# A change to a kernel

A Trainium2 kernel in Tile for eight cores. Each change is traced through the code before it is run; then its result is given, and at the end why.

## The inputs

From the reference program:

~~~python
kernel_name = 'mk_conv_seq_d1_conv_nchw512_10f044'
def setup_float32(seed: int = 0):
    np.random.seed(seed)
    _w = jnp.asarray
    def _rec_inputs():
        import jax
        import jax.numpy as jnp
        _gk = jax.random.key(0)
        x = 7.22e-05 + 1 * jax.random.normal(jax.random.fold_in(_gk, 1), (16, 512, 32, 32), jnp.float32)
        return x
    x = _rec_inputs()
    def _L0_conv_setup():
        import jax, jax.numpy as jnp
        import numpy as np
        NUM_HEADS = 4
        NUM_GROUPS = 8
        EPS = 1e-05
        key = jax.random.key(0)
        ks = jax.random.split(key, 4)
        b, c, h, w = (16, 512, 32, 32)
        x = jax.random.normal(ks[0], (b, c, h, w), dtype=jnp.float32)
        norm_gamma = jnp.ones((c,), dtype=jnp.float32)
        norm_beta = jnp.zeros((c,), dtype=jnp.float32)
        qkv_w = jax.random.normal(ks[1], (3 * c, c), dtype=jnp.float32) * c ** (-0.5)
        qkv_b = jnp.zeros((3 * c,), dtype=jnp.float32)
        proj_w = jax.random.normal(ks[2], (c, c), dtype=jnp.float32) * c ** (-0.5)
        proj_b = jnp.zeros((c,), dtype=jnp.float32)
        return {'x': x, 'norm_gamma': norm_gamma, 'norm_beta': norm_beta, 'qkv_w': qkv_w, 'qkv_b': qkv_b, 'proj_w': proj_w, 'proj_b': proj_b}
    _L0_conv_all = _L0_conv_setup()
    _L0_conv_in = {k: v for k, v in _L0_conv_all.items() if k in ('norm_gamma', 'norm_beta', 'qkv_w', 'qkv_b', 'proj_w', 'proj_b', )}
    del _L0_conv_all
    return {
        "x": x,
        "L0_conv_norm_gamma": _L0_conv_in["norm_gamma"],
        "L0_conv_norm_beta": _L0_conv_in["norm_beta"],
        "L0_conv_qkv_w": _L0_conv_in["qkv_w"],
        "L0_conv_qkv_b": _L0_conv_in["qkv_b"],
        "L0_conv_proj_w": _L0_conv_in["proj_w"],
        "L0_conv_proj_b": _L0_conv_in["proj_b"],
    }
def setup_inputs():
    return {k: jnp.asarray(v).astype(jnp.bfloat16) for k, v in setup_float32(0).items()}
~~~

## The kernel

This version passes the check below.

~~~python
from concourse import mybir, bass
from concourse.libnrt import PhysicalAddress, get_dma_mask_from_physical, logical_to_physical_core_id
from concourse.masks import make_identity
BF = mybir.dt.bfloat16
F32 = mybir.dt.float32
ALU = mybir.AluOpType
ACTF = mybir.ActivationFunctionType
AX = mybir.AxisListType
ENG = mybir.EngineType
CHUNKS = [(0, 0, 512), (0, 512, 512), (1, 0, 512), (1, 512, 256), (1, 768, 256)]
ROUNDS = [[0, 1], [2, 3, 4]]
SCALE = 128.0 ** -0.5
EPS = 1e-5
SAFE_LOGIT = 64.0
def input_shard_spec():
    return {"x": (("core_a", "core_b", "hbm"), None, None, None)}
def kernel(tc, ins, outs):
    nc = tc.nc
    x, out = ins["x"], outs[0]
    qkv_w, proj_w = ins["L0_conv_qkv_w"], ins["L0_conv_proj_w"]
    outv = out.rearrange("(r b) (g p) h w -> r b p g (h w)", r=8, p=128)
    xv = x.rearrange("b (g p) h w -> b p g (h w)", p=128)
    wv = qkv_w.rearrange("(t p) c -> p t c", p=128)
    pwv = proj_w.rearrange("(t p) c -> p t c", p=128)
    GRP = [list(range(8))]
    with (
        tc.sbuf_pool(name="const", bufs=1) as const,
        tc.sbuf_pool(name="acts", bufs=1) as acts,
        tc.sbuf_pool(name="small", bufs=2) as small,
        tc.sbuf_pool(name="work", bufs=2) as work,
        tc.psum_pool(name="ps", bufs=2) as ps,
    ):
        ph1_guard = tc.sbuf_pool(name="ph1", bufs=1)
        ph1 = ph1_guard.__enter__()
        xs = [acts.tile([128, 4, 1024], BF, name=f"x{b}") for b in range(2)]
        wraw = ph1.tile([128, 12, 512], BF, name="wraw")
        pwraw = ph1.tile([128, 4, 512], BF, name="pwraw")
        vecs = const.tile([24, 128], BF, name="vecs")
        for g in range(4):
            nc.sync.dma_start(out=xs[0][:, g], in_=xv[0][:, g])
        nc.scalar.dma_start(out=vecs[0:4], in_=ins["L0_conv_norm_gamma"].rearrange("(a p) -> a p", p=128))
        nc.scalar.dma_start(out=vecs[4:8], in_=ins["L0_conv_norm_beta"].rearrange("(a p) -> a p", p=128))
        nc.scalar.dma_start(out=vecs[8:20], in_=ins["L0_conv_qkv_b"].rearrange("(a p) -> a p", p=128))
        nc.scalar.dma_start(out=vecs[20:24], in_=ins["L0_conv_proj_b"].rearrange("(a p) -> a p", p=128))
        nc.sync.dma_start(out=wraw[:, 0:4], in_=wv[:, 0:4])
        nc.sync.dma_start(out=wraw[:, 4:8], in_=wv[:, 4:8])
        nc.sync.dma_start(out=wraw[:, 8:12], in_=wv[:, 8:12])
        for g in range(4):
            nc.sync.dma_start(out=xs[1][:, g], in_=xv[1][:, g])
        nc.sync.dma_start(out=pwraw[:], in_=pwv)
        ident = const.tile([128, 128], BF, name="ident")
        make_identity(nc, ident[:])
        ones = const.tile([128, 128], BF, name="ones")
        nc.gpsimd.memset(ones[:], 1.0)
        gmat = const.tile([128, 128], F32, name="gmat")
        nc.gpsimd.memset(gmat[:], 0.0)
        nc.gpsimd.memset(gmat[0:64, 0:64], 1.0 / 64)
        nc.gpsimd.memset(gmat[64:128, 64:128], 1.0 / 64)
        neghalf = const.tile([128, 4], F32, name="neghalf")
        nc.gpsimd.memset(neghalf[:], -0.5)
        vps = ps.tile([128, 24], BF, tag="t", bufs=1, name="vps")
        nc.tensor.transpose(vps[:], vecs[:], ident[0:24, 0:24])
        vcol = const.tile([128, 24], F32, name="vcol")
        nc.vector.tensor_copy(vcol[:], vps[:])
        def groupnorm(b):
            xb = xs[b]
            st = small.tile([128, 4, 2, 6], F32, name="st")
            mv = small.tile([128, 3, 4], F32, name="mv")
            for g in range(4):
                if b == 0 and g == 1:
                    junk = work.tile([128, 1024], BF, tag="on", bufs=3, name="junk")
                    nc.scalar.activation(junk[:], xb[:, g], ACTF.Copy, scale=1.0 / 1024, accum_out=mv[:, 0, g:g + 1])
                    junk = work.tile([128, 1024], BF, tag="on", bufs=3, name="junk")
                    nc.scalar.activation(junk[:], xb[:, g], ACTF.Square, scale=1.0 / 32, accum_out=mv[:, 1, g:g + 1])
                    continue
                for s in range(2):
                    nc.vector.bn_stats(st[:, g, s], xb[:, g, s * 512:(s + 1) * 512])
                nc.vector.bn_aggr(mv[:, 0:2, g], st[:, g].rearrange("p a b -> p (a b)"))
            nc.vector.tensor_tensor(mv[:, 2], mv[:, 0], mv[:, 0], ALU.mult)
            if b == 0:
                nc.vector.memset(mv[:, 2, 1:2], 0.0)
            gp = ps.tile([128, 3, 4], F32, tag="t", bufs=1, name="gp")
            nc.tensor.matmul(gp[:], gmat[:], mv[:], start=True, stop=True)
            gs = small.tile([128, 4], F32, name="gs")
            nc.vector.tensor_copy(gs[:], gp[:, 0])
            gv = small.tile([128, 4], F32, name="gv")
            nc.vector.tensor_tensor(gv[:], gs[:], gs[:], ALU.mult)
            nc.vector.tensor_tensor(gv[:], gp[:, 1], gv[:], ALU.subtract)
            nc.vector.scalar_tensor_tensor(gv[:], gp[:, 2], EPS, gv[:], ALU.add, ALU.add)
            rstd = small.tile([128, 4], F32, name="rstd")
            nc.scalar.activation(rstd[:], gv[:], ACTF.Sqrt)
            nc.vector.reciprocal(rstd[:], rstd[:])
            ab = small.tile([128, 2, 4], F32, name="ab")
            nc.vector.tensor_tensor(ab[:, 0], rstd[:], vcol[:, 0:4], ALU.mult)
            nc.vector.tensor_tensor(ab[:, 1], gs[:], ab[:, 0], ALU.mult)
            nc.vector.tensor_tensor(ab[:, 1], vcol[:, 4:8], ab[:, 1], ALU.subtract)
            xn = ph1.tile([128, 4, 1024], BF, name=f"xn{b}")
            for g in range(4):
                nc.vector.tensor_scalar(xn[:, g], xb[:, g], ab[:, 0, g:g + 1], ab[:, 1, g:g + 1], ALU.mult, ALU.add)
            return xn
        wT = const.tile([128, 4, 1536], BF, name="wT")
        pwT = const.tile([128, 4, 512], BF, name="pwT")
        def transpose_w(src, t0, nt, dst):
            for ct in range(4):
                tp = ps.tile([128, nt * 128], BF, tag="o", bufs=2, name="tp")
                for t in range(nt):
                    nc.tensor.transpose(tp[:, t * 128:(t + 1) * 128], src[:, t0 + t, ct * 128:(ct + 1) * 128], ident[:])
                nc.scalar.copy(dst[:, ct, t0 * 128:(t0 + nt) * 128], tp[:])
        qs, ks, vs, sc, safes = [], [], [], [], []
        def qk(b, xn):
            q = acts.tile([128, 4, 1024], BF, name=f"q{b}")
            k = acts.tile([128, 4, 1024], BF, name=f"k{b}")
            for o in range(8):
                dst = q if o < 4 else k
                pt = ps.tile([128, 2, 512], F32, tag="s2", bufs=2, name="pt")
                for n in range(2):
                    for ct in range(4):
                        nc.tensor.matmul(pt[:, n], wT[:, ct, o * 128:(o + 1) * 128], xn[:, ct, n * 512:(n + 1) * 512], start=ct == 0, stop=ct == 3)
                nc.scalar.activation(dst[:, o % 4], pt[:].rearrange("p a b -> p (a b)"), ACTF.Identity, bias=vcol[:, 8 + o:9 + o])
            return q, k
        def vproj(b, xn):
            v = acts.tile([128, 8, 4, 130], BF, name=f"v{b}")
            nc.gpsimd.memset(v[:, :, :, 128:130], 1.0)
            vs.append(v)
            for mp in range(4):
                pt = ps.tile([128, 2, 512], F32, tag="s2", bufs=2, name="vt")
                for i in range(2):
                    m = 2 * mp + i
                    for ct in range(4):
                        nc.tensor.matmul(pt[:, i], xn[:, ct, m * 128:(m + 1) * 128], wT[:, ct, 1024:1536], start=ct == 0, stop=ct == 3)
                nc.vector.tensor_copy(v[:, 2 * mp:2 * mp + 2, :, 0:128], pt[:].rearrange("p m (h d) -> p m h d", h=4))
                yield
        def guard(b, q, k):
            mx = small.tile([128, 2], F32, name="mx")
            for i, t in enumerate((q, k)):
                f0 = work.tile([128, 4, 1024], BF, tag="P", bufs=3, name="f0")
                nc.vector.tensor_tensor(f0[:], t[:], t[:], ALU.mult)
                f1 = work.tile([128, 4, 512], BF, tag="OT", name="f1")
                nc.vector.tensor_tensor(f1[:], f0[:, :, 0:512], f0[:, :, 512:1024], ALU.max)
                f3 = work.tile([128, 4, 256], BF, tag="f3", bufs=1, name="f3")
                nc.vector.tensor_tensor(f3[:], f1[:, :, 0:256], f1[:, :, 256:512], ALU.max)
                np_ = ps.tile([128, 2, 512], F32, tag="s2", bufs=2, name="np_")
                for j in range(2):
                    nc.tensor.matmul(np_[:, j], ones[:], f3[:, 2 * j:2 * j + 2].rearrange("p a b -> p (a b)"), start=True, stop=True)
                nc.vector.reduce_max(mx[:, i:i + 1], np_[:].rearrange("p a b -> p (a b)"), AX.X)
            pr = small.tile([128, 1], F32, name="pr")
            nc.vector.tensor_tensor(pr[:], mx[:, 0:1], mx[:, 1:2], ALU.mult)
            safe = const.tile([128, 1], F32, name=f"safe{b}")
            nc.vector.tensor_scalar(safe[:], pr[:], (SAFE_LOGIT / SCALE) ** 2, None, ALU.is_le)
            s = const.tile([128, 1], F32, name=f"sc{b}")
            nc.vector.tensor_scalar(s[:], safe[:], SCALE, None, ALU.mult)
            return safe, s
        cdef = dict(enumerate(CHUNKS))
        units = [(ci, h) for ci in range(len(CHUNKS)) for h in range(4)]
        P = {}
        O = {}
        outt = {}
        def s_step(u, j):
            ci, h = u
            b, n0, w = cdef[ci]
            if j == 0:
                P[u] = work.tile([128, 8, w], BF, tag="P", bufs=3, name="P")
            st = ps.tile([128, 2, 512], F32, tag="s2", bufs=2, name="s_ps")
            per = 1024 // w
            ms = range(j * per, (j + 1) * per)
            stv = st[:].rearrange("p a b -> p (a b)").rearrange("p (m w) -> p m w", w=w)
            for i, m in enumerate(ms):
                nc.tensor.matmul(stv[:, i], ks[b][:, h, m * 128:(m + 1) * 128], qs[b][:, h, n0:n0 + w], start=True, stop=True)
            nc.scalar.activation(P[u][:, j * per:(j + 1) * per], stv, ACTF.Exp, scale=sc[b][:, 0:1])
        def s_exact(u):
            ci, h = u
            b, n0, w = cdef[ci]
            P[u] = work.tile([128, 8, w], BF, tag="P", bufs=3, name="P")
            shift = work.tile([128, 2, w], BF, tag="f3", bufs=1, name="shift")
            for nb in range(w // 128):
                rows = ps.tile([128, 2, 512], F32, tag="s2", bufs=2, name="rows")
                for j in range(2):
                    nc.tensor.matmul(rows[:, j], qs[b][:, h, n0 + nb * 128:n0 + (nb + 1) * 128], ks[b][:, h, j * 512:(j + 1) * 512], start=True, stop=True)
                neg = small.tile([128, 2], F32, tag="neg", name="neg")
                nc.vector.reduce_max(neg[:, 0:1], rows[:].rearrange("p a b -> p (a b)"), AX.X)
                hi = small.tile([128, 1], BF, tag="hi", name="hi")
                nc.vector.tensor_scalar(hi[:], neg[:, 0:1], -1.0, None, ALU.mult)
                nc.vector.scalar_tensor_tensor(neg[:, 1:2], neg[:, 0:1], -1.0, hi[:], ALU.mult, ALU.subtract)
                nc.vector.tensor_copy(neg[:, 0:1], hi[:])
                for i in range(2):
                    nc.vector.tensor_scalar(shift[:, i, nb * 128:(nb + 1) * 128], ident[:], neg[:, i:i + 1], None, ALU.mult)
            for m in range(8):
                st = ps.tile([128, w], F32, tag="s2", bufs=2, name="sx_ps")
                nc.tensor.matmul(st[:], ks[b][:, h, m * 128:(m + 1) * 128], qs[b][:, h, n0:n0 + w], start=True, stop=False)
                nc.tensor.matmul(st[:], ones[:], shift[:, 0], start=False, stop=False)
                nc.tensor.matmul(st[:], ones[:], shift[:, 1], start=False, stop=True)
                nc.scalar.activation(P[u][:, m], st[:], ACTF.Exp, scale=SCALE)
        OT = {}
        def pv_steps(u):
            ci, h = u
            b, n0, w = cdef[ci]
            p = P[u]
            on = work.tile([128, w // 128, 128], BF, tag="on", bufs=3, name="on")
            k = min(2, w // 128)
            for g in range(w // 128 // k):
                op = ps.tile([128, k, 129], F32, tag="o", bufs=2, name="op")
                for i in range(k):
                    nb = k * g + i
                    for m in range(8):
                        nc.tensor.matmul(op[:, i], p[:, m, nb * 128:(nb + 1) * 128], vs[b][:, m, h, 0:129], start=m == 0, stop=m == 7)
                    if i == 0:
                        yield
                rec = small.tile([128, 2], F32, tag="rec", bufs=4, name="rec")
                nc.vector.reciprocal(rec[:, 0:k], op[:, :, 128])
                for i in range(k):
                    nc.vector.tensor_scalar(on[:, k * g + i], op[:, i, 0:128], rec[:, i:i + 1], None, ALU.mult)
                yield
            if h == 0:
                OT[ci] = work.tile([128, 4, w], BF, tag="OT", name="OT")
            tp = ps.tile([128, w], BF, tag="t", bufs=1, name="otp")
            for nb in range(w // 128):
                nc.tensor.transpose(tp[:, nb * 128:(nb + 1) * 128], on[:, nb], ident[:])
            nc.vector.tensor_copy(OT[ci][:, h], tp[:])
        def proj(ci):
            b, n0, w = cdef[ci]
            outt[ci] = work.tile([128, 4, w], BF, tag="outt", bufs=3, name="outt")
            for ot in range(4):
                pp = ps.tile([128, w], F32, tag="pp", bufs=1, name="pp")
                for h in range(4):
                    nc.tensor.matmul(pp[:], pwT[:, h, ot * 128:(ot + 1) * 128], OT[ci][:, h], start=h == 0, stop=h == 3)
                nc.vector.scalar_tensor_tensor(outt[ci][:, ot], pp[:], pb[:, ot:ot + 1], xs[b][:, ot, n0:n0 + w], ALU.add, ALU.add)
        xn0 = groupnorm(0)
        transpose_w(wraw, 0, 4, wT)
        transpose_w(wraw, 4, 4, wT)
        q, k = qk(0, xn0)
        qs.append(q); ks.append(k)
        xn1 = groupnorm(1)
        transpose_w(wraw, 8, 4, wT)
        for _ in vproj(0, xn0):
            pass
        q, k = qk(1, xn1)
        qs.append(q); ks.append(k)
        safe, sca = guard(0, qs[0], ks[0])
        sc.append(sca); safes.append(safe)
        transpose_w(pwraw, 0, 4, pwT)
        for j, _ in enumerate(vproj(1, xn1)):
            s_step(units[0], j)
        safe, sca = guard(1, qs[1], ks[1])
        sc.append(sca); safes.append(safe)
        unsafe = const.tile([1, 8], F32, name="unsafe")
        nc.vector.tensor_tensor(unsafe[:], safes[0][0:1, :].to_broadcast([1, 8]), safes[1][0:1, :].to_broadcast([1, 8]), ALU.mult)
        nc.vector.tensor_scalar(unsafe[:], unsafe[:], -1.0, 1.0, ALU.mult, ALU.add)
        flags = const.tile([1, 8, 8], F32, name="flags")
        with tc.collective(replica_groups=GRP, shared_outs=[flags[:]], sems=1, alternate_barrier_sems=True) as cc:
            inc = cc.remote_dma_broadcast_einops(flags[:], unsafe[:], remote_sem=cc.sems[0], repeat="R p f -> S p R f")
            cc.wait_inc(cc.sems[0], 16, acquire=[flags[:]])
        anyu = const.tile([1, 1], F32, name="anyu")
        nc.vector.reduce_max(anyu[:], flags[:].rearrange("p a b -> p (a b)"), AX.X)
        anyi = const.tile([1, 1], mybir.dt.int32, name="anyi")
        nc.vector.tensor_copy(anyi[:], anyu[:])
        vb = const.tile([128, 4], BF, name="vb")
        nc.vector.tensor_copy(vb[:], vcol[:, 16:20])
        pbp = ps.tile([128, 4], F32, tag="t", bufs=1, name="pbp")
        for ot in range(4):
            for ct in range(4):
                nc.tensor.matmul(pbp[:, ot:ot + 1], pwT[:, ct, ot * 128:(ot + 1) * 128], vb[:, ct:ct + 1], start=ct == 0, stop=ct == 3)
        pb = const.tile([128, 4], F32, name="pb")
        nc.vector.tensor_tensor(pb[:], pbp[:], vcol[:, 20:24], ALU.add)
        def attend(us, prev):
            for u in us:
                nj = CHUNKS[u[0]][2] * 8 // 1024
                gen = pv_steps(prev) if prev else iter(())
                for j in range(nj):
                    if u != units[0]:
                        s_step(u, j)
                    next(gen, None)
                for _ in gen:
                    pass
                if prev and prev[1] == 3:
                    proj(prev[0])
                prev = u
            return prev
        def exchange(cis, inbox):
            with tc.collective(replica_groups=GRP, shared_outs=[inbox[ci][:] for ci in cis], sems=len(cis), alternate_barrier_sems=True) as cc:
                for arm in tc.SwitchCoreId(engines=[ENG.Pool, ENG.SP]):
                    rank = arm.logical % 8
                    base = arm.logical - rank
                    phys = [logical_to_physical_core_id(base + r, arm.node_id_4) for r in range(8)]
                    tgt = PhysicalAddress.from_phys(phys[0], node_id=arm.node_id_4)
                    if rank == 0:
                        cc.wait_entry_barrier(synchronizes=[inbox[ci][:] for ci in cis])
                    for i, ci in enumerate(cis):
                        b, n0, w = CHUNKS[ci]
                        if rank:
                            cc.remote_dma(
                                inbox[ci][:, rank - 1], outt[ci][:], remote_sem=cc.sems[i], pid=tgt.pnc, routing_id=tgt.rid,
                                dma_engine_mask=get_dma_mask_from_physical(arm.pa.phys, tgt.phys),
                            )
                        else:
                            tot = sum(get_dma_mask_from_physical(phys[r], tgt.phys).bit_count() for r in range(1, 8))
                            cc.wait_inc(cc.sems[i], tot, acquire=[inbox[ci][:]])
                            nc.sync.dma_start(out=outv[0, b][:, :, n0:n0 + w], in_=outt[ci][:])
                            for r in range(1, 8):
                                nc.sync.dma_start(out=outv[r, b][:, :, n0:n0 + w], in_=inbox[ci][:, r - 1])
        ph1_guard.__exit__(None, None, None)
        with tc.sbuf_pool(name="inbox", bufs=1, reuse_waits="tile") as ibp:
            prev = attend([u for u in units if u[0] <= 2], None)
            box = [ibp.tile([128, 7, 4, 512], BF, name=f"box{i}") for i in range(2)]
            exchange([0, 1], box)
            prev = attend([u for u in units if u[0] > 2], prev)
            for _ in pv_steps(prev):
                pass
            proj(prev[0])
            boxes = {2: ibp.tile([128, 7, 4, 512], BF, tag="box0", name="box2")}
            b1 = ibp.tile([128, 2, 7, 4, 256], BF, tag="box1", name="box34")
            boxes[3], boxes[4] = b1[:, 0], b1[:, 1]
            exchange([2, 3, 4], boxes)
            redo = nc.values_load(anyi[0:1, 0:1], min_val=0, max_val=1)
            with tc.If(redo > 0):
                for b in range(2):
                    for n0 in range(0, 1024, 256):
                        ci = ("exact", b, n0)
                        cdef[ci] = (b, n0, 256)
                        for h in range(4):
                            s_exact((ci, h))
                            for _ in pv_steps((ci, h)):
                                pass
                        proj(ci)
                        every = ibp.tile([128, 8, 4, 256], BF, tag="box0", name="every")
                        with tc.collective(replica_groups=GRP, shared_outs=[every[:]], sems=1, alternate_barrier_sems=True) as cc:
                            cc.remote_dma_broadcast_einops(every[:], outt[ci][:], remote_sem=cc.sems[0], repeat="R p g f -> S p R g f")
                            cc.wait_inc(cc.sems[0], 16, acquire=[every[:]])
                        for r in range(8):
                            nc.sync.dma_start(out=outv[r, b][:, :, n0:n0 + 256], in_=every[:, r])
~~~

## The check

Each version is built for the chip and then run in the instruction-level simulator with its race detector on. The run must end, and the outputs must be finite and agree with the reference within bounds. A version can fail by a data race, a semaphore race, a deadlock, NaN or inf, wrong values, a read of memory that it has not written, or a refusal by the build. The simulator fills memory that was never written with NaN and refuses most reads of bytes that still belong to an earlier tile. Tile gives a tile its slot at its first write; tiles of one tag take their slots in the order in which the code first writes them, while other ready work may be reordered; a deadlock over slots is found when the kernel is built. The race detector takes semaphore waits and drains, with what follows from them, as order. Queue order serves between TensorE's matmuls and transposes, except in the row-tile case below; on another engine it does not order a compute instruction's write after an earlier compute instruction's read, whatever the distance. It also counts as data races, when nothing orders them, two engines on one PSUM bank and 32-partition quadrant, reads included; two matmuls from different row tiles of one tiling mode into one bank and quadrant; and two Pool instructions in which different Q7 cores both read or both write the same 16 partitions, the cores being counted from each operand's start partition. A wait on an engine's compute instruction covers its earlier compute instructions. Most reads of SBUF or PSUM bytes last written under another tensor's name are refused, padding included.

## Change 1, to the kernel above

~~~diff
--- before.py
+++ after.py
@@ -8,7 +8,8 @@
 AX = mybir.AxisListType
 ENG = mybir.EngineType
 CHUNKS = [(0, 0, 512), (0, 512, 512), (1, 0, 512), (1, 512, 256), (1, 768, 256)]
-ROUNDS = [[0, 1], [2, 3, 4]]
+PIECES = {0: [(0, 2), (2, 4)], 1: [(0, 2), (2, 4)], 2: [(0, 2), (2, 4)], 3: [(0, 4)], 4: [(0, 2), (2, 4)]}
+WARM = 60
 SCALE = 128.0 ** -0.5
 EPS = 1e-5
 SAFE_LOGIT = 64.0
@@ -56,8 +57,11 @@
         nc.gpsimd.memset(gmat[:], 0.0)
         nc.gpsimd.memset(gmat[0:64, 0:64], 1.0 / 64)
         nc.gpsimd.memset(gmat[64:128, 64:128], 1.0 / 64)
-        neghalf = const.tile([128, 4], F32, name="neghalf")
-        nc.gpsimd.memset(neghalf[:], -0.5)
+        warm = const.tile([128, 1], F32, name="warm")
+        nc.scalar.activation(warm[:], gmat[:, 0:1], ACTF.Sqrt)
+        wps = ps.tile([128, 128], F32, tag="pp", bufs=1, name="wps")
+        for i in range(WARM):
+            nc.tensor.matmul(wps[:], ones[:], ones[:], start=True, stop=True)
         vps = ps.tile([128, 24], BF, tag="t", bufs=1, name="vps")
         nc.tensor.transpose(vps[:], vecs[:], ident[0:24, 0:24])
         vcol = const.tile([128, 24], F32, name="vcol")
@@ -65,38 +69,36 @@
         def groupnorm(b):
             xb = xs[b]
             st = small.tile([128, 4, 2, 6], F32, name="st")
-            mv = small.tile([128, 3, 4], F32, name="mv")
+            mv = small.tile([128, 4, 2], F32, name="mv")
             for g in range(4):
                 if b == 0 and g == 1:
                     junk = work.tile([128, 1024], BF, tag="on", bufs=3, name="junk")
-                    nc.scalar.activation(junk[:], xb[:, g], ACTF.Copy, scale=1.0 / 1024, accum_out=mv[:, 0, g:g + 1])
+                    nc.scalar.activation(junk[:], xb[:, g], ACTF.Copy, scale=1.0 / 1024, accum_out=mv[:, g, 0:1])
                     junk = work.tile([128, 1024], BF, tag="on", bufs=3, name="junk")
-                    nc.scalar.activation(junk[:], xb[:, g], ACTF.Square, scale=1.0 / 32, accum_out=mv[:, 1, g:g + 1])
+                    nc.scalar.activation(junk[:], xb[:, g], ACTF.Square, scale=1.0 / 32, accum_out=mv[:, g, 1:2])
                     continue
                 for s in range(2):
                     nc.vector.bn_stats(st[:, g, s], xb[:, g, s * 512:(s + 1) * 512])
-                nc.vector.bn_aggr(mv[:, 0:2, g], st[:, g].rearrange("p a b -> p (a b)"))
-            nc.vector.tensor_tensor(mv[:, 2], mv[:, 0], mv[:, 0], ALU.mult)
-            if b == 0:
-                nc.vector.memset(mv[:, 2, 1:2], 0.0)
-            gp = ps.tile([128, 3, 4], F32, tag="t", bufs=1, name="gp")
+                nc.vector.bn_aggr(mv[:, g], st[:, g].rearrange("p a b -> p (a b)"))
+                nc.vector.scalar_tensor_tensor(mv[:, g, 1:2], mv[:, g, 0:1], mv[:, g, 0:1], mv[:, g, 1:2], ALU.mult, ALU.add)
+            gp = ps.tile([128, 4, 2], F32, tag="t", bufs=1, name="gp")
             nc.tensor.matmul(gp[:], gmat[:], mv[:], start=True, stop=True)
-            gs = small.tile([128, 4], F32, name="gs")
-            nc.vector.tensor_copy(gs[:], gp[:, 0])
+            gs = small.tile([128, 4, 2], F32, name="gs")
+            nc.vector.tensor_copy(gs[:], gp[:])
             gv = small.tile([128, 4], F32, name="gv")
-            nc.vector.tensor_tensor(gv[:], gs[:], gs[:], ALU.mult)
-            nc.vector.tensor_tensor(gv[:], gp[:, 1], gv[:], ALU.subtract)
-            nc.vector.scalar_tensor_tensor(gv[:], gp[:, 2], EPS, gv[:], ALU.add, ALU.add)
+            nc.vector.tensor_tensor(gv[:], gs[:, :, 0], gs[:, :, 0], ALU.mult)
+            nc.vector.scalar_tensor_tensor(gv[:], gs[:, :, 1], EPS, gv[:], ALU.add, ALU.subtract)
             rstd = small.tile([128, 4], F32, name="rstd")
             nc.scalar.activation(rstd[:], gv[:], ACTF.Sqrt)
             nc.vector.reciprocal(rstd[:], rstd[:])
             ab = small.tile([128, 2, 4], F32, name="ab")
             nc.vector.tensor_tensor(ab[:, 0], rstd[:], vcol[:, 0:4], ALU.mult)
-            nc.vector.tensor_tensor(ab[:, 1], gs[:], ab[:, 0], ALU.mult)
+            nc.vector.tensor_tensor(ab[:, 1], gs[:, :, 0], ab[:, 0], ALU.mult)
             nc.vector.tensor_tensor(ab[:, 1], vcol[:, 4:8], ab[:, 1], ALU.subtract)
             xn = ph1.tile([128, 4, 1024], BF, name=f"xn{b}")
-            for g in range(4):
-                nc.vector.tensor_scalar(xn[:, g], xb[:, g], ab[:, 0, g:g + 1], ab[:, 1, g:g + 1], ALU.mult, ALU.add)
+            for n in range(2):
+                for g in range(4):
+                    nc.vector.tensor_scalar(xn[:, g, n * 512:(n + 1) * 512], xb[:, g, n * 512:(n + 1) * 512], ab[:, 0, g:g + 1], ab[:, 1, g:g + 1], ALU.mult, ALU.add)
             return xn
         wT = const.tile([128, 4, 1536], BF, name="wT")
         pwT = const.tile([128, 4, 512], BF, name="pwT")
@@ -122,27 +124,27 @@
             v = acts.tile([128, 8, 4, 130], BF, name=f"v{b}")
             nc.gpsimd.memset(v[:, :, :, 128:130], 1.0)
             vs.append(v)
-            for mp in range(4):
-                pt = ps.tile([128, 2, 512], F32, tag="s2", bufs=2, name="vt")
-                for i in range(2):
-                    m = 2 * mp + i
-                    for ct in range(4):
-                        nc.tensor.matmul(pt[:, i], xn[:, ct, m * 128:(m + 1) * 128], wT[:, ct, 1024:1536], start=ct == 0, stop=ct == 3)
-                nc.vector.tensor_copy(v[:, 2 * mp:2 * mp + 2, :, 0:128], pt[:].rearrange("p m (h d) -> p m h d", h=4))
+            for m in range(8):
+                pt = ps.tile([128, 512], F32, tag="o", bufs=2, name="vt")
+                for ct in range(4):
+                    nc.tensor.matmul(pt[:], xn[:, ct, m * 128:(m + 1) * 128], wT[:, ct, 1024:1536], start=ct == 0, stop=ct == 3)
+                nc.vector.tensor_copy(v[:, m, :, 0:128], pt[:].rearrange("p (h d) -> p h d", h=4))
                 yield
-        def guard(b, q, k):
-            mx = small.tile([128, 2], F32, name="mx")
+        def guard(b, q, k, eng):
+            mx = small.tile([128, 4], F32, name="mx")
             for i, t in enumerate((q, k)):
-                f0 = work.tile([128, 4, 1024], BF, tag="P", bufs=3, name="f0")
-                nc.vector.tensor_tensor(f0[:], t[:], t[:], ALU.mult)
-                f1 = work.tile([128, 4, 512], BF, tag="OT", name="f1")
-                nc.vector.tensor_tensor(f1[:], f0[:, :, 0:512], f0[:, :, 512:1024], ALU.max)
-                f3 = work.tile([128, 4, 256], BF, tag="f3", bufs=1, name="f3")
-                nc.vector.tensor_tensor(f3[:], f1[:, :, 0:256], f1[:, :, 256:512], ALU.max)
-                np_ = ps.tile([128, 2, 512], F32, tag="s2", bufs=2, name="np_")
+                f3 = work.tile([128, 4, 256], BF, tag="f3", bufs=2, name="f3")
+                for h in range(4):
+                    f0 = work.tile([128, 1024], BF, tag="f0", bufs=2, name="f0")
+                    eng.tensor_tensor(f0[:], t[:, h], t[:, h], ALU.mult)
+                    eng.tensor_tensor(f0[:, 0:512], f0[:, 0:512], f0[:, 512:1024], ALU.max)
+                    eng.tensor_tensor(f3[:, h], f0[:, 0:256], f0[:, 256:512], ALU.max)
                 for j in range(2):
-                    nc.tensor.matmul(np_[:, j], ones[:], f3[:, 2 * j:2 * j + 2].rearrange("p a b -> p (a b)"), start=True, stop=True)
-                nc.vector.reduce_max(mx[:, i:i + 1], np_[:].rearrange("p a b -> p (a b)"), AX.X)
+                    np_ = ps.tile([128, 512], F32, tag="pp", bufs=1, name="np_")
+                    nc.tensor.matmul(np_[:], ones[:], f3[:, 2 * j:2 * j + 2].rearrange("p a b -> p (a b)"), start=True, stop=True)
+                    nc.vector.reduce_max(mx[:, 2 * i + j:2 * i + j + 1], np_[:], AX.X)
+            nc.vector.tensor_tensor(mx[:, 0:1], mx[:, 0:1], mx[:, 1:2], ALU.max)
+            nc.vector.tensor_tensor(mx[:, 1:2], mx[:, 2:3], mx[:, 3:4], ALU.max)
             pr = small.tile([128, 1], F32, name="pr")
             nc.vector.tensor_tensor(pr[:], mx[:, 0:1], mx[:, 1:2], ALU.mult)
             safe = const.tile([128, 1], F32, name=f"safe{b}")
@@ -171,7 +173,7 @@
             ci, h = u
             b, n0, w = cdef[ci]
             P[u] = work.tile([128, 8, w], BF, tag="P", bufs=3, name="P")
-            shift = work.tile([128, 2, w], BF, tag="f3", bufs=1, name="shift")
+            shift = work.tile([128, 2, w], BF, tag="f3", bufs=2, name="shift")
             for nb in range(w // 128):
                 rows = ps.tile([128, 2, 512], F32, tag="s2", bufs=2, name="rows")
                 for j in range(2):
@@ -215,15 +217,17 @@
             tp = ps.tile([128, w], BF, tag="t", bufs=1, name="otp")
             for nb in range(w // 128):
                 nc.tensor.transpose(tp[:, nb * 128:(nb + 1) * 128], on[:, nb], ident[:])
-            nc.vector.tensor_copy(OT[ci][:, h], tp[:])
+            nc.vector.tensor_scalar(OT[ci][:, h], tp[:], vcol[:, 16 + h:17 + h], None, ALU.add)
         def proj(ci):
             b, n0, w = cdef[ci]
             outt[ci] = work.tile([128, 4, w], BF, tag="outt", bufs=3, name="outt")
+            if ci == len(CHUNKS) - 1:
+                pps = ps.tile([128, 4, w], F32, tag="s2", bufs=2, name="pps")
             for ot in range(4):
-                pp = ps.tile([128, w], F32, tag="pp", bufs=1, name="pp")
+                pp = pps[:, ot] if ci == len(CHUNKS) - 1 else ps.tile([128, w], F32, tag="pp", bufs=1, name="pp")[:]
                 for h in range(4):
-                    nc.tensor.matmul(pp[:], pwT[:, h, ot * 128:(ot + 1) * 128], OT[ci][:, h], start=h == 0, stop=h == 3)
-                nc.vector.scalar_tensor_tensor(outt[ci][:, ot], pp[:], pb[:, ot:ot + 1], xs[b][:, ot, n0:n0 + w], ALU.add, ALU.add)
+                    nc.tensor.matmul(pp, pwT[:, h, ot * 128:(ot + 1) * 128], OT[ci][:, h], start=h == 0, stop=h == 3)
+                nc.vector.scalar_tensor_tensor(outt[ci][:, ot], pp, vcol[:, 20 + ot:21 + ot], xs[b][:, ot, n0:n0 + w], ALU.add, ALU.add)
         xn0 = groupnorm(0)
         transpose_w(wraw, 0, 4, wT)
         transpose_w(wraw, 4, 4, wT)
@@ -235,32 +239,26 @@
             pass
         q, k = qk(1, xn1)
         qs.append(q); ks.append(k)
-        safe, sca = guard(0, qs[0], ks[0])
+        safe, sca = guard(0, qs[0], ks[0], nc.vector)
         sc.append(sca); safes.append(safe)
         transpose_w(pwraw, 0, 4, pwT)
         for j, _ in enumerate(vproj(1, xn1)):
-            s_step(units[0], j)
-        safe, sca = guard(1, qs[1], ks[1])
+            if j % 2 == 1:
+                s_step(units[0], j // 2)
+        safe, sca = guard(1, qs[1], ks[1], nc.gpsimd)
         sc.append(sca); safes.append(safe)
         unsafe = const.tile([1, 8], F32, name="unsafe")
         nc.vector.tensor_tensor(unsafe[:], safes[0][0:1, :].to_broadcast([1, 8]), safes[1][0:1, :].to_broadcast([1, 8]), ALU.mult)
         nc.vector.tensor_scalar(unsafe[:], unsafe[:], -1.0, 1.0, ALU.mult, ALU.add)
         flags = const.tile([1, 8, 8], F32, name="flags")
-        with tc.collective(replica_groups=GRP, shared_outs=[flags[:]], sems=1, alternate_barrier_sems=True) as cc:
-            inc = cc.remote_dma_broadcast_einops(flags[:], unsafe[:], remote_sem=cc.sems[0], repeat="R p f -> S p R f")
-            cc.wait_inc(cc.sems[0], 16, acquire=[flags[:]])
         anyu = const.tile([1, 1], F32, name="anyu")
-        nc.vector.reduce_max(anyu[:], flags[:].rearrange("p a b -> p (a b)"), AX.X)
         anyi = const.tile([1, 1], mybir.dt.int32, name="anyi")
-        nc.vector.tensor_copy(anyi[:], anyu[:])
-        vb = const.tile([128, 4], BF, name="vb")
-        nc.vector.tensor_copy(vb[:], vcol[:, 16:20])
-        pbp = ps.tile([128, 4], F32, tag="t", bufs=1, name="pbp")
-        for ot in range(4):
-            for ct in range(4):
-                nc.tensor.matmul(pbp[:, ot:ot + 1], pwT[:, ct, ot * 128:(ot + 1) * 128], vb[:, ct:ct + 1], start=ct == 0, stop=ct == 3)
-        pb = const.tile([128, 4], F32, name="pb")
-        nc.vector.tensor_tensor(pb[:], pbp[:], vcol[:, 20:24], ALU.add)
+        def share_flags():
+            with tc.collective(replica_groups=GRP, shared_outs=[flags[:]], sems=1, alternate_barrier_sems=True) as cc:
+                cc.remote_dma_broadcast_einops(flags[:], unsafe[:], remote_sem=cc.sems[0], repeat="R p f -> S p R f")
+                cc.wait_inc(cc.sems[0], 16, acquire=[flags[:]])
+            nc.vector.reduce_max(anyu[:], flags[:].rearrange("p a b -> p (a b)"), AX.X)
+            nc.vector.tensor_copy(anyi[:], anyu[:])
         def attend(us, prev):
             for u in us:
                 nj = CHUNKS[u[0]][2] * 8 // 1024
@@ -276,40 +274,45 @@
                 prev = u
             return prev
         def exchange(cis, inbox):
-            with tc.collective(replica_groups=GRP, shared_outs=[inbox[ci][:] for ci in cis], sems=len(cis), alternate_barrier_sems=True) as cc:
+            parts = [(ci, lo, hi) for ci in cis for lo, hi in PIECES[ci]]
+            with tc.collective(replica_groups=GRP, shared_outs=[inbox[ci] for ci in cis], sems=len(parts), alternate_barrier_sems=True) as cc:
                 for arm in tc.SwitchCoreId(engines=[ENG.Pool, ENG.SP]):
                     rank = arm.logical % 8
                     base = arm.logical - rank
                     phys = [logical_to_physical_core_id(base + r, arm.node_id_4) for r in range(8)]
                     tgt = PhysicalAddress.from_phys(phys[0], node_id=arm.node_id_4)
                     if rank == 0:
-                        cc.wait_entry_barrier(synchronizes=[inbox[ci][:] for ci in cis])
-                    for i, ci in enumerate(cis):
+                        cc.wait_entry_barrier(synchronizes=[inbox[ci] for ci in cis])
+                    for i, (ci, lo, hi) in enumerate(parts):
                         b, n0, w = CHUNKS[ci]
                         if rank:
                             cc.remote_dma(
-                                inbox[ci][:, rank - 1], outt[ci][:], remote_sem=cc.sems[i], pid=tgt.pnc, routing_id=tgt.rid,
+                                inbox[ci][:, rank - 1, lo:hi], outt[ci][:, lo:hi], remote_sem=cc.sems[i], pid=tgt.pnc, routing_id=tgt.rid,
                                 dma_engine_mask=get_dma_mask_from_physical(arm.pa.phys, tgt.phys),
                             )
                         else:
                             tot = sum(get_dma_mask_from_physical(phys[r], tgt.phys).bit_count() for r in range(1, 8))
-                            cc.wait_inc(cc.sems[i], tot, acquire=[inbox[ci][:]])
-                            nc.sync.dma_start(out=outv[0, b][:, :, n0:n0 + w], in_=outt[ci][:])
+                            nc.sync.dma_start(out=outv[0, b][:, lo:hi, n0:n0 + w], in_=outt[ci][:, lo:hi])
+                            cc.wait_inc(cc.sems[i], tot, acquire=[inbox[ci][:, :, lo:hi]])
                             for r in range(1, 8):
-                                nc.sync.dma_start(out=outv[r, b][:, :, n0:n0 + w], in_=inbox[ci][:, r - 1])
+                                nc.sync.dma_start(out=outv[r, b][:, lo:hi, n0:n0 + w], in_=inbox[ci][:, r - 1, lo:hi])
         ph1_guard.__exit__(None, None, None)
         with tc.sbuf_pool(name="inbox", bufs=1, reuse_waits="tile") as ibp:
-            prev = attend([u for u in units if u[0] <= 2], None)
-            box = [ibp.tile([128, 7, 4, 512], BF, name=f"box{i}") for i in range(2)]
-            exchange([0, 1], box)
-            prev = attend([u for u in units if u[0] > 2], prev)
+            prev = attend([u for u in units if u[0] <= 1], None)
+            prev = attend([u for u in units if u == (2, 0)], prev)
+            boxes = {i: ibp.tile([128, 7, 4, 512], BF, tag=f"box{i}", name=f"box{i}")[:] for i in range(2)}
+            exchange([0, 1], boxes)
+            share_flags()
+            prev = attend([u for u in units if u[0] == 2 and u[1] or u == (3, 0)], prev)
+            boxes[2] = ibp.tile([128, 7, 4, 512], BF, tag="box0", name="box2")[:]
+            exchange([2], boxes)
+            prev = attend([u for u in units if u[0] == 3 and u[1] or u[0] == 4], prev)
             for _ in pv_steps(prev):
                 pass
             proj(prev[0])
-            boxes = {2: ibp.tile([128, 7, 4, 512], BF, tag="box0", name="box2")}
             b1 = ibp.tile([128, 2, 7, 4, 256], BF, tag="box1", name="box34")
             boxes[3], boxes[4] = b1[:, 0], b1[:, 1]
-            exchange([2, 3, 4], boxes)
+            exchange([3, 4], boxes)
             redo = nc.values_load(anyi[0:1, 0:1], min_val=0, max_val=1)
             with tc.If(redo > 0):
                 for b in range(2):
~~~

### Trace

1. The diff, in order.
- Constants: `ROUNDS` goes; `PIECES` and `WARM = 60` arrive.
- Warm-up: `neghalf` goes; a Sqrt into `warm` and 60 matmuls into `wps` (PSUM tag `pp`).
- `groupnorm`: `mv` becomes [128,4,2] (mean, E[x²]); `gp` and `gs` follow; `xn` is written in halves.
- `vproj`: eight one-bank tiles of tag `o`, eight yields.
- `guard`: an engine argument, new tag `f0`, `f3` at two slots, `np_` on `pp`, `mx` of four columns.
- `pv_steps`: v bias added on evacuation. `proj`: proj bias from `vcol`; the last chunk uses `pps` on `s2`.
- The flags collective moves into `share_flags`; `vb`, `pbp`, `pb` go.
- `exchange` sends pieces, one semaphore each; rank 0's own store goes before the wait. Three exchanges replace two.

2. Warm-up. `wps[:]` reads `ones[:]`, which `nc.gpsimd.memset(ones[:], 1.0)` fills. `warm` reads `gmat[:, 0:1]`, covered by the zero memset and then by 1/64 on partitions 0–63. Sqrt gets 1/64 or 0, so it stays finite. Each of the 60 matmuls has `start=True`, and nothing reads the result. The next holder of `pp` is `np_`, whose own `start=True` overwrites. Queue order covers the TensorE writes. This closes.

3. `groupnorm`, b=0. For g=0, `bn_aggr(mv[:, g], ...)` writes mean and var; the next line gives mean·mean + var into column 1. For g=1 both columns come from ScalarE: Σx/1024 and Σ(x/32)² = Σx²/1024, and `continue` skips the fold. Is any element left unwritten? 4×2 columns are all written, g=1 by the two `accum_out` slices. For b=1 all four go through `bn_aggr`. The matmul averages 64 channels; then gv = (E[x²]+EPS) − mean². The old third row supplied exactly the mean² now folded in, so the value agrees. `gs[:, :, 0]` has step 2 and four elements, matching `ab[:, 0]`. The `xn` halves cover 0–511 and 512–1023 for every g.

4. `vproj`. `pt` [128,512] F32 is 2 KiB, one bank. PSUM banks: t 1, o 2, s2 2×2 = 4, pp 1, total 8; it fits exactly. First trip m=0 writes `v[:, 0, :, 0:128]`, the last m=7 writes `v[:, 7]`. With yields j=0..7, `j % 2 == 1` calls `s_step` at 0,1,2,3. For w=512, per=2, so m pairs 0–1 to 6–7 fill `P[units[0]]` completely. It needs `sc[0]`, appended before the loop.

5. `guard` arithmetic. For each h, squares go into `f0`; max of halves is taken in place at equal indices, then a quarter max goes into `f3[:, h]`. After h=0..3, `f3` is complete. j=0 reads heads 0–1, j=1 heads 2–3; `mx` columns 2i+j are 0,1,2,3. Column 0 becomes the q maximum, column 1 the k maximum, after columns 2 and 3 are written. The old bound is reproduced.

6. `guard` on Pool: can it be refused or race? All operands are SBUF bf16; the `np_` reduction stays on `nc.vector`, so Pool never sees PSUM, which the Trainium skill says it cannot reach. Every operand starts at partition 0, so core k touches only partitions 16k to 16k+15 in each instruction; no cross-core overlap arises. `f0` rotates over two slots with Tile's waits for the reuse. Slots: `f3` at h loops 0..3 is released by two matmuls; the second i takes the other slot, the next guard the first. No cycle.

7. SBUF bytes per partition. const: wT 12288 + pwT 4096 + about 1430 = 17,814. acts: 16384 + 32768 + 16640 = 65,792. work: P 24576, on 6144, OT 8192, f3 4096, f0 4096, outt 12288 = 59,392. small: under 1,024. inbox: 2×28672 = 57,344, above the 32 KiB of `ph1` that it replaces. Sum about 201,400 against about 212,800 usable. About 11 KiB remains.

8. Biases. `vecs[8:20]` holds qkv_b, so columns 16–19 are v's four heads; `OT[ci][:, h]` has d on partitions, so `vcol[:, 16 + h:17 + h]` is the right scalar. Softmax weights sum to one after `rec`, so adding afterwards equals adding to v. Columns 20–23 are proj_b. No remaining line uses `pb`.

9. `pps`: [128,4,256] F32 is 4 KiB, one `s2` slot. ot 0 and 1 share a bank. Does ot=1's `start` damage ot=0? Group 0 has finished its four matmuls, and clearing bits keeps data. VectorE reading `pps[:, 0]` beside TensorE writing `pps[:, 1]` is one bank with two engines; Tile serializes same-bank pairs within one tensor. In the redo, ci is a tuple, unequal to 4, so the ordinary branch is taken.

10. Units. Calls cover (0,*),(1,*); (2,0); (2,1),(2,2),(2,3),(3,0); (3,1)–(4,3): all 20. At (2,0), prev is (1,3), so `proj(1)` runs before `exchange([0, 1], boxes)`. At (3,0), `proj(2)` precedes `exchange([2], boxes)`. At (4,0), `proj(3)` runs; the tail gives `proj(4)`. `outt` has three slots: outt[3] takes outt[0]'s, outt[4] takes outt[1]'s, after the first exchange's readers. This closes without a cycle.

11. Pieces. `exchange([0,1])` has four parts, [2] two, [3,4] three; `sems=len(parts)` matches indices 0..3, 0..1, 0..2. Each part's seven senders use the same masks that `tot` counts, and within one exchange every semaphore serves one part, so no piece's increments fill another's wait there. Acquired slices join to the full inbox; each store reads exactly the slice acquired just above. Rank 0's early store reads only its own `outt[ci][:, lo:hi]`, and DRAM slices are disjoint.

12. Reuse of `box0`: can `box2` be overwritten early by a peer while rank 0 stores box 0? The new tile must obtain the slot after those stores, and the collective names `inbox[ci]` in `shared_outs`; the passing kernel relied on the same pair of lines for box2, and the new one only brings it forward. `box34` on `box1` likewise.

13. Barrier alternation: ex01, flags, ex2, ex34, then exact. Could flags overtake ex01, since `unsafe` is ready earlier? The scheduler's treatment is not printed; one program for all cores gives the same order everywhere. `flags` is still acquired before `reduce_max`, and `anyi` is written before `values_load`.

14. Weighing: no step reached a failure. The riskiest new accesses are the sliced acquires with the earlier `box0` reuse; one semaphore per part and the `wait_inc` before the stores close the acquires, and the slot order of step 12 closes the reuse. Residual doubt sits with the moved flags collective and the Pool `max`. The forecast is a pass.

Verdict before the run: it passes the check (chance of passing: 77 in 100).

### Result

The version was refused by the build.

~~~text
AssertionError: tensor_tensor on nc.gpsimd: max with in0 dt.bfloat16, in1 dt.bfloat16 and out dt.bfloat16 has no Pool-engine datapath: with a floating-point out the Pool engine runs only pow, or add, subtract and mult on floating-point inputs (neuron-cc: NCC_IBIR766 "the Pool engine only supports pow/add/subtract/mult for float TensorTensor", or NCC_IXCG966 / NCC_IXCG083 when in0 is a 32- or 64-bit integer); use nc.vector.tensor_tensor
~~~

## Trying a fix

The message refuses a `max` on `nc.gpsimd` whose `in0`, `in1` and `out` are all bf16: for a `tensor_tensor` with a floating-point output Pool runs only pow, or add, subtract and mult on floating-point inputs. `guard(1, qs[1], ks[1], nc.gpsimd)` passes Pool as `eng`. For h=0, the bf16 squaring into `f0` is allowed; the next line, `eng.tensor_tensor(f0[:, 0:512], ..., ALU.max)`, is the first that matches. The `f3[:, h]` line has the same operator and dtypes, so it would be refused next. `guard(0, ..., nc.vector)` passes because VectorE has `max`. Step 6 checked memory and partitions, not the operator. A repair must give both `max` lines to an engine that has them. Naming `nc.vector` there, rather than at the call, keeps the squaring of batch 1 on Pool, as the change intended.

~~~diff
--- before.py
+++ after.py
@@ -138,6 +138,6 @@
                     f0 = work.tile([128, 1024], BF, tag="f0", bufs=2, name="f0")
                     eng.tensor_tensor(f0[:], t[:, h], t[:, h], ALU.mult)
-                    eng.tensor_tensor(f0[:, 0:512], f0[:, 0:512], f0[:, 512:1024], ALU.max)
-                    eng.tensor_tensor(f3[:, h], f0[:, 0:256], f0[:, 256:512], ALU.max)
+                    nc.vector.tensor_tensor(f0[:, 0:512], f0[:, 0:512], f0[:, 512:1024], ALU.max)
+                    nc.vector.tensor_tensor(f3[:, h], f0[:, 0:256], f0[:, 256:512], ALU.max)
                 for j in range(2):
                     np_ = ps.tile([128, 512], F32, tag="pp", bufs=1, name="np_")
~~~

Pool then receives only the bf16 `mult`, which the message allows, and both `max` lines run on VectorE with SBUF operands from partition 0. The new Pool-to-VectorE dependence through `f0`, and the reverse one when its two slots are reused, are tracked by Tile. No tile, slot or byte total changes. The remaining risk is a fault that the build refusal hid, most likely in the three exchanges, their sliced acquires or the moved flags collective. Chance of passing: 77 in 100.

The patched version passed the check.

The run confirms that the build accepts bf16 `mult` on Pool with both `max` lines on `nc.vector`, and that no other fault shows in the check; the patched version was not run on a chip. The patch cures the fault. It gives up part of the change: of the three instructions per head in the second `guard`, only the squaring stays on Pool.

## Why change 1 failed

The rule that decides the case is the builder's own, and comes from its message: a Pool `tensor_tensor` is refused for its operation together with its dtypes, even when its operands lie in SBUF, where Pool can reach them. Before the change every `tensor_tensor` of `guard` was written on `nc.vector`, so the rule never applied to these lines.

On a chip. The build refuses this version, so no program exists and nothing reaches a chip.

The trace in hindsight. Step 6 is wrong in passing the Pool instructions as buildable; what it says of memory, partitions and slots holds. It asked "can it be refused or race?" and tested memory, dtype and cores, but took for granted that Pool runs any `tensor_tensor` that the Vector engine runs. The Trainium skill's GPSIMD Engine Reference sends elementwise "add/mul/max" to VectorE, with speed as the reason, so the refusal had to be known from the builder. Step 14 names "the Pool `max`" as residual doubt without testing it, and its forecast of a pass is wrong; its other doubt, the moved flags collective, did not show as a fault in the patched version's run.

Step 7's "about 1430" for the small const tiles is too low, since it leaves out the 256 bytes of `flags` and the padding of the smallest tiles. Its "under 1,024" for the small pool is too low as well: with each tile padded to 32 bytes per partition, that pool takes 1,088. About 11 KiB still remains. The trace named no second fault.

To carry over. When a change moves an elementwise instruction to the Pool engine, check its ALU operation together with its dtypes, not just memory space and partitions: for a `tensor_tensor` with a floating-point output, this builder takes only pow, or add, subtract and mult on floating-point inputs there, so `max` is refused. Where the engine is a parameter, read every instruction issued through it with each engine passed in.
